# A change to a kernel

A Trainium2 kernel in raw Bass. Each change is traced through the code before it is run; then its result is given, and at the end why.

## The inputs

From the reference program:

~~~python
kernel_name = 'mk_flamingo_gated_d1_seqx_r2_c07e27'
~~~

The reference program's inputs, by name, type and shape:

~~~text
x: float32 [32, 100, 512]
ctx_1024: float32 [32, 722, 512]
g_xattn: float32 [1]
g_ffn: float32 [1]
L0_xattn_wq: float32 [512, 512]
L0_xattn_bq: float32 [512]
L0_xattn_wk: float32 [512, 512]
L0_xattn_bk: float32 [512]
L0_xattn_wv: float32 [512, 512]
L0_xattn_bv: float32 [512]
L0_xattn_wo: float32 [512, 512]
L0_xattn_bo: float32 [512]
L0_ffn_g_info: float32 [12, 2, 512]
L0_ffn_W_qkv: float32 [512, 1536]
L0_ffn_W_proj: float32 [512, 512]
L0_ffn_b_proj: float32 [512]
~~~

## The kernel

This version passes the check below. Parts that the changes do not touch are left out, as marked.

~~~python
from contextlib import ExitStack
import numpy as np
import concourse.bass as bass
from concourse import mybir
F32 = mybir.dt.float32
F32R = mybir.dt.float32r
ALU = mybir.AluOpType
ACT = mybir.ActivationFunctionType
AX = mybir.AxisListType
P = 128
B, S, D = 32, 100, 512
C = 722
H, HD = 16, 32
KT = D // P
HPT = P // HD
REG = 5
ROWS = B * S
EPS = 1e-5
LOGIT_SCALE = HD ** -0.5
THRESHOLD = 0.9
MASKED = -1e30
class Tally:
    def __init__(self, sem, base=0):
        self.sem, self.base, self.n = sem, base, 0
    def done(self, instruction):
        instruction.then_inc(self.sem, 1)
        self.n += 1
    def wait(self, engine, back=0):
        engine.wait_ge(self.sem, self.base + (self.n - back))
class Memory:
    def __init__(self, nc, ctx, prefix):
        self.nc, self.ctx, self.prefix = nc, ctx, prefix
    def sb(self, name, shape, dt=F32):
        return self.ctx.enter_context(self.nc.sbuf_tensor(self.prefix + name, shape, dt))
    def ps(self, name, shape):
        return self.ctx.enter_context(self.nc.psum_tensor(self.prefix + name, shape, F32))
    def sem(self, name):
        return self.ctx.enter_context(self.nc.semaphore(self.prefix + name))
def f32(ap):
    return ap.bitcast(F32)
def repeated(ap, dim, times):
    shape = list(ap.shape)
    shape[dim] = times
    return ap.broadcast_to(shape)
def row_of(vector, partitions):
    return repeated(vector.rearrange("(a n) -> a n", a=1), 0, partitions)
def three_products(pe, out, left_hi, left_lo, right_hi, right_lo, first, last):
    pe.matmul(out, left_hi, right_hi, start=first, stop=False)
    pe.matmul(out, left_hi, right_lo, start=False, stop=False)
    return pe.matmul(out, left_lo, right_hi, start=False, stop=last)
GB = 4
GROUPS = B // GB
GS = GB * S
def stage_queries(nc, x, wq, bq, ident_dram, q_parts):
    with ExitStack() as ctx:
        m = Memory(nc, ctx, "q_")
        ident = m.sb("ident", [P, P])
# ... lines 58 to 67 left out
        bank = [m.ps(f"bank{i}", [P, 512]) for i in range(8)]
# ... lines 69 to 79 left out
        def _(sp):
            sp.dma_start(rows[:], x_groups[0]).then_inc(rows_in, 16)
            sp.dma_start(w_raw[:], wq.rearrange("(k p) n -> p k n", p=P)).then_inc(loaded, 16)
            sp.dma_start(bias[:], bq.rearrange("(k p) -> p k", p=P), allow_slow_non_contiguous=True).then_inc(loaded, 16)
            sp.dma_start(ident[:], ident_dram).then_inc(loaded, 16)
            def store(g):
                sp.wait_ge(q_hi_ready, g * KT + KT)
                sp.wait_ge(q_lo_ready, g * KT + KT)
                for part, t in enumerate((q_hi, q_lo)):
                    dst = q_parts[part].rearrange("(k p) n -> p k n", p=P)
                    sp.dma_start(dst[:, :, bass.ds(g * GS, GS)], f32(t[:])).then_inc(stored, 16)
            with sp.Fori(0, GROUPS - 1) as g:
                sp.wait_ge(normed_ready, g + 1)
                sp.dma_start(rows[:], x_groups[g + 1]).then_inc(rows_in, 16)
                store(g)
            store(GROUPS - 1)
            sp.wait_ge(stored, 32 * GROUPS)
        @block.vector
        def _(dve):
            dve.memset(eps[:], EPS).then_inc(eps_set, 1)
            dve.wait_ge(loaded, 48)
            dve.wait_ge(w_split, 1)
            dve.tensor_tensor(w_lo[:], w_raw[:], w_hi[:], ALU.subtract).then_inc(w_split, 1)
            STEPS = GB + GB + 1
            def normalise(g):
                step = Tally(dve_step, g * STEPS)
                dve.wait_ge(rows_in, g * 16 + 16)
                for r in range(GB):
                    step.done(dve.bn_stats(stats[:, r, :], rows[:, r, :]))
                step.wait(dve)
                dve.sem_inc(stats_seen, 1)
                for r in range(GB):
                    step.done(dve.bn_aggr(moments[:, r, :], stats[:, r, :]))
                dve.wait_ge(act_std, g + 1)
                step.done(dve.reciprocal(rstd[:], std[:]))
                step.wait(dve)
                for r in range(GB):
                    last = dve.tensor_scalar(normed[:, r, :], rows[:, r, :], moments[:, r, 0:1],
                                             rstd[:, r:r + 1], ALU.subtract, ALU.mult)
                last.then_inc(normed_ready, 1)
            def split_rows(g):
                for k in range(KT):
                    dve.wait_ge(xt_hi_ready, g * KT + k + 1)
                    dve.tensor_tensor(xt_lo[:, k, :], turned[k][:, 0:GS], xt_hi[:, k, :],
                                      ALU.subtract).then_inc(xt_lo_ready, 1)
            def split_queries(g):
                for k in range(KT):
                    dve.wait_ge(q_hi_ready, g * KT + k + 1)
                    dve.scalar_tensor_tensor(q_lo[:, k, :], product[k][:, 0:GS], bias[:, k:k + 1],
                                             q_hi[:, k, :], ALU.add, ALU.subtract).then_inc(q_lo_ready, 1)
            normalise(0)
            split_rows(0)
            with dve.Fori(0, GROUPS - 1) as g:
                normalise(g + 1)
                split_queries(g)
                split_rows(g + 1)
            split_queries(GROUPS - 1)
        @block.scalar
        def _(act):
            act.wait_ge(loaded, 48)
            act.activation(w_hi[:], w_raw[:], ACT.Copy).then_inc(w_split, 1)
            act.wait_ge(eps_set, 1)
            def roots(g):
                act.wait_ge(dve_step, g * (2 * GB + 1) + 2 * GB)
                act.activation(std[:], moments[:, :, 1], ACT.Sqrt, bias=eps[0:S, :]).then_inc(act_std, 1)
            def split_rows(g):
                for k in range(KT):
                    act.wait_ge(turned_ready, g * KT + k + 1)
                    act.activation(xt_hi[:, k, :], turned[k][:, 0:GS], ACT.Copy).then_inc(xt_hi_ready, 1)
            def split_queries(g, stores_before):
                for k in range(KT):
                    act.wait_ge(product_ready, g * KT + k + 1)
                    if k == 0 and stores_before:
                        act.wait_ge(stored, g * 32)
                    act.activation(q_hi[:, k, :], product[k][:, 0:GS], ACT.Identity,
                                   bias=bias[:, k:k + 1]).then_inc(q_hi_ready, 1)
            roots(0)
            split_rows(0)
            roots(1)
            split_queries(0, False)
            split_rows(1)
            with act.Fori(1, GROUPS - 1) as g:
                roots(g + 1)
                split_queries(g, True)
                split_rows(g + 1)
            split_queries(GROUPS - 1, True)
        @block.tensor
        def _(pe):
            pe.wait_ge(loaded, 48)
            def turn(g):
                pe.wait_ge(normed_ready, g + 1)
                for k in range(KT):
                    for r in range(GB):
                        last = pe.transpose(turned[k][:, r * S:(r + 1) * S],
                                            normed[:, r, k * P:(k + 1) * P], ident[0:S, 0:S])
                    last.then_inc(turned_ready, 1)
            def project(g):
                pe.wait_ge(xt_lo_ready, g * KT + KT)
                for n in range(KT):
                    for k in range(KT):
                        cols = slice(n * P, (n + 1) * P)
                        last = three_products(pe, product[n][:, 0:GS], w_hi[:, k, cols], w_lo[:, k, cols],
                                              xt_hi[:, k, :], xt_lo[:, k, :], k == 0, k == KT - 1)
                    last.then_inc(product_ready, 1)
            turn(0)
            pe.wait_ge(w_split, 2)
            project(0)
            turn(1)
            with pe.Fori(1, GROUPS - 1) as g:
                pe.wait_ge(q_lo_ready, g * KT)
                project(g)
                turn(g + 1)
            pe.wait_ge(q_lo_ready, (GROUPS - 1) * KT)
            project(GROUPS - 1)
CT = -(-C // P)
CPAD = CT * P
C_LAST = C - (CT - 1) * P
HALF = (C // 2 + 1) // 2 * 2
HALVES = (slice(0, HALF), slice(HALF, C))
MAX_HALVES = (slice(0, HALF), slice(C - HALF, C))
STACK = 3 * HD
SROWS = STACK + H
VW = 2 * HD + 2
HG = 4
PR = 4
FRONT = [("values", 0), ("peak", 0), ("peak", 1), ("values", 1), ("peak", 2), ("peak", 3), ("peak", 4),
         ("values", 2), ("peak", 5), ("peak", 6), ("peak", 7), ("values", 3), ("peak", 8), ("peak", 9),
         ("peak", 10), ("values", 4), ("peak", 11), ("peak", 12), ("peak", 13), ("values", 5),
         ("peak", 14), ("peak", 15)]
TURNS = [("turn", t) for t in range(CT)]
KEYS = [("keys", n) for n in range(2 * KT)]
KEYS_AFTER = {2: 0, 4: 1, 6: 2, 8: 3, 10: 4, 11: 5, 13: 6, 15: 7}
TURNS_AFTER = {0: (0, 1, 2), 1: (3, 4, 5)}
def batch_plan(with_next):
    plan = list(FRONT) + [("shift", 0)]
    for h in range(H + 2):
        if h < H:
            plan.append(("scores", h))
        if with_next:
            plan += [("turn", t) for t in TURNS_AFTER.get(h, ())]
            if h in KEYS_AFTER:
                plan.append(("keys", KEYS_AFTER[h]))
        if h >= 2:
            plan.append(("mix", h - 2))
    return plan
A_USES = CT + CT + 2 * KT
A_FIRST = CT + 2 * KT
def work_use(kind, index, b):
    if kind == "values":
        return index, A_FIRST + b * A_USES + index
    at = index if kind == "turn" else CT + index
    return (at, at) if b is None else (CT + at, A_FIRST + b * A_USES + CT + at)
def stage_cross(nc, context, wk, bk, wv, bv, ident_dram, neg_ident_dram, q_parts, attn):
    with ExitStack() as ctx:
        m = Memory(nc, ctx, "c_")
        ident = m.sb("ident", [P, P])
        neg_ident = m.sb("neg_ident", [H, H])
        rows = m.sb("rows", [P, CT, D])
        wk_hi, wk_lo = m.sb("wk_hi", [P, KT, D], F32R), m.sb("wk_lo", [P, KT, D], F32R)
        wv_hi, wv_lo = m.sb("wv_hi", [P, KT, D], F32R), m.sb("wv_lo", [P, KT, D], F32R)
        key_bias = m.sb("key_bias", [P, KT])
        value_bias = m.sb("value_bias", [S, D])
        ct_hi, ct_lo = m.sb("ct_hi", [P, KT, C], F32R), m.sb("ct_lo", [P, KT, C], F32R)
        k_hi = [m.sb(f"k_hi{i}", [P, C], F32R) for i in range(2)]
        k_lo = [m.sb(f"k_lo{i}", [P, C], F32R) for i in range(2)]
        k_stack = m.sb("k_stack", [SROWS, H, CPAD], F32R)
        q_stack = m.sb("q_stack", [SROWS, H, S], F32R)
        v = m.sb("v", [P, CT, H, VW], F32R)
        peak = m.sb("peak", [S, H])
        prob = [m.sb(f"prob{i}", [P, CT, S]) for i in range(2)]
        p_hi = [m.sb(f"p_hi{i}", [P, CT, S], F32R) for i in range(PR)]
        p_lo = [m.sb(f"p_lo{i}", [P, CT, S], F32R) for i in range(PR)]
        mixed = m.sb("mixed", [S, H, VW])
        joined = m.sb("joined", [S, H, HD])
        inv_sum = m.sb("inv_sum", [S, H])
# ... lines 255 to 257 left out
        pair = [m.ps(f"pair{i}", [P, 2, 512]) for i in range(2)]
        mix = [m.ps(f"mix{i}", [P, 512]) for i in range(2)]
        shift_bank = mix[0][:, 384:384 + S]
        consts_in, w_in, w_hi_done, w_lo_done = m.sem("consts_in"), m.sem("w_in"), m.sem("w_hi_done"), m.sem("w_lo_done")
        cleared = m.sem("cleared")
        rows_in, q_in = m.sem("rows_in"), m.sem("q_in")
        k_in = [m.sem(f"k_in{n}") for n in range(KT)]
        work_full, work_hi, work_lo = m.sem("work_full"), m.sem("work_hi"), m.sem("work_lo")
        peak_full, peak_done = m.sem("peak_full"), m.sem("peak_done")
        shift_full, shift_done = m.sem("shift_full"), m.sem("shift_done")
        scores_full, exp_hi_done, exp_done = m.sem("scores_full"), m.sem("exp_hi_done"), m.sem("exp_done")
        p_lo_done, mix_done = m.sem("p_lo_done"), m.sem("mix_done")
        mixed_done, finish, out_ready, stored = m.sem("mixed_done"), m.sem("finish"), m.sem("out_ready"), m.sem("stored")
        block = ctx.enter_context(nc.Block())
        def c_rows(t):
            return P if t < CT - 1 else C_LAST
        @block.sync
        def _(sp):
            sp.dma_start(ident[:], ident_dram).then_inc(consts_in, 16)
            sp.dma_start(neg_ident[:], neg_ident_dram).then_inc(consts_in, 16)
            sp.dma_start(key_bias[:], bk.rearrange("(k p) -> p k", p=P), allow_slow_non_contiguous=True).then_inc(consts_in, 16)
            sp.dma_start(value_bias[:], row_of(bv, S)).then_inc(consts_in, 16)
            sp.dma_start(raw_w, wk.rearrange("(k p) n -> p k n", p=P)).then_inc(w_in, 16)
            sp.wait_ge(w_hi_done, 1)
            sp.wait_ge(w_lo_done, 1)
            sp.dma_start(raw_w, wv.rearrange("(k p) n -> p k n", p=P)).then_inc(w_in, 16)
            sp.wait_ge(w_hi_done, 2)
            sp.wait_ge(w_lo_done, 2)
            def load_rows(b):
                whole = (CT - 1) * P
                sp.dma_start(rows[:, 0:CT - 1, :], context[b, 0:whole, :].rearrange("(t p) d -> p t d", p=P)
                             ).then_inc(rows_in, 16)
                sp.dma_start(rows[0:C_LAST, CT - 1, :], context[b, whole:C, :]).then_inc(rows_in, 16)
            def stack_queries(b):
                for n, part in enumerate((0, 0, 1)):
                    src = q_parts[part].rearrange("(h d) n -> d h n", d=HD)[:, :, bass.ds(b * S, S)]
                    sp.dma_start(f32(q_stack[n * HD:(n + 1) * HD, :, :]), src).then_inc(q_in, 16)
            def stack_keys(n):
                for j in range(HPT):
                    for place, part in enumerate((k_hi, k_lo, k_hi)):
                        sp.dma_start(f32(k_stack[place * HD:(place + 1) * HD, n * HPT + j, 0:C]),
                                     f32(part[n % 2][j * HD:(j + 1) * HD, :])).then_inc(k_in[n], 16)
            load_rows(0)
            sp.wait_ge(cleared, 2)
            stack_queries(0)
            for n in range(KT):
                sp.wait_ge(work_lo, CT + 2 * n + 2)
                stack_keys(n)
            with sp.Fori(0, B - 1) as b:
                sp.wait_ge(work_full, A_FIRST - 2 * KT + b * A_USES)
                load_rows(b + 1)
                for n in range(KT):
                    use = work_use("keys", 2 * n + 1, b)[1]
                    sp.wait_ge(work_lo, use + 1)
                    stack_keys(n)
                sp.wait_ge(scores_full, b * H + H)
                stack_queries(b + 1)
                sp.wait_ge(out_ready, b + 1)
                sp.dma_start(attn[bass.ds(b * S, S), :], out_rows[:]).then_inc(stored, 16)
            sp.wait_ge(out_ready, B)
            sp.dma_start(attn[(B - 1) * S:B * S, :], out_rows[:]).then_inc(stored, 16)
            sp.wait_ge(stored, 16 * B)
        @block.gpsimd
        def _(pool):
            fills = [(k_stack[:, :, C:CPAD], 0.0), (k_stack[STACK:SROWS, :, 0:C], 1.0),
                     (v[:, CT - 1, :, :], 0.0), (v[0:C_LAST, CT - 1, :, 2 * HD:2 * HD + 1], 1.0),
                     (v[:, 0:CT - 1, :, 2 * HD + 1:VW], 0.0), (v[:, 0:CT - 1, :, 2 * HD:2 * HD + 1], 1.0)]
            for n, (part, value) in enumerate(fills):
                if n:
                    pool.wait_ge(cleared, n)
                pool.memset(f32(part), value).then_inc(cleared, 1)
        @block.scalar
        def _(act):
            for n, w in enumerate((wk_hi, wv_hi)):
                act.wait_ge(w_in, 16 * n + 16)
                act.activation(w[:], raw_w, ACT.Copy).then_inc(w_hi_done, 1)
            act.wait_ge(consts_in, 64)
            act.wait_ge(cleared, 6)
            def emit(kind, i, b):
                if kind in ("values", "turn", "keys"):
                    local, use = work_use(kind, i, b)
                    bank = work[local % 2]
                    act.wait_ge(work_full, use + 1)
                    if kind == "values":
                        r = c_rows(i)
                        ins = act.activation(v[0:r, i, :, 0:HD],
                                             bank[0:r, :].rearrange("p (h d) -> p h d", d=HD), ACT.Copy)
                    elif kind == "turn":
                        r = c_rows(i)
                        ins = act.activation(ct_hi[:, :, i * P:i * P + r],
                                             bank[:, 0:KT * r].rearrange("p (k c) -> p k c", k=KT), ACT.Copy)
                    else:
                        n, half = divmod(i, 2)
                        if half == 0 and not (b is None and n < 2):
                            before = (n + 2) % KT
                            times = 0 if b is None else b + 1
                            act.wait_ge(k_in[before], (times + (1 if n >= 2 else 0)) * 16 * 3 * HPT)
                        cols = HALVES[half]
                        ins = act.activation(k_hi[n % 2][:, cols], bank[:, 0:cols.stop - cols.start],
                                             ACT.Identity, bias=key_bias[:, n:n + 1])
                    ins.then_inc(work_hi, 1)
                elif kind == "scores":
                    act.wait_ge(scores_full, b * H + i + 1)
                    logits = pair[i % 2][:, :, 0:CT // 2 * S]
                    if i >= PR:
                        act.wait_ge(mix_done, b * H + i - PR + 1)
                    act.activation(p_hi[i % PR][:, :, :].rearrange("p (a t) s -> p a (t s)", a=2), logits,
                                   ACT.Exp).then_inc(exp_hi_done, 1)
                    if i >= 2:
                        act.wait_ge(p_lo_done, b * H + i - 1)
                    act.activation(prob[i % 2][:, :, :].rearrange("p (a t) s -> p a (t s)", a=2), logits,
                                   ACT.Exp).then_inc(exp_done, 1)
            for kind, i in TURNS + KEYS:
                emit(kind, i, None)
            with act.Fori(0, B - 1) as b:
                for kind, i in batch_plan(True):
                    emit(kind, i, b)
            for kind, i in batch_plan(False):
                emit(kind, i, B - 1)
        @block.vector
        def _(dve):
            for n, (hi, lo) in enumerate(((wk_hi, wk_lo), (wv_hi, wv_lo))):
                dve.wait_ge(w_hi_done, n + 1)
                dve.tensor_tensor(lo[:], raw_w, hi[:], ALU.subtract).then_inc(w_lo_done, 1)
            dve.wait_ge(consts_in, 64)
            dve.wait_ge(cleared, 6)
            FINISH = 3
            def emit(kind, i, b):
                if kind in ("values", "turn", "keys"):
                    local, use = work_use(kind, i, b)
                    bank = work[local % 2]
                    dve.wait_ge(work_hi, use + 1)
                    if kind == "values":
                        r = c_rows(i)
                        ins = dve.tensor_tensor(v[0:r, i, :, HD:2 * HD],
                                                bank[0:r, :].rearrange("p (h d) -> p h d", d=HD),
                                                v[0:r, i, :, 0:HD], ALU.subtract)
                    elif kind == "turn":
                        r = c_rows(i)
                        cols = slice(i * P, i * P + r)
                        ins = dve.tensor_tensor(ct_lo[:, :, cols],
                                                bank[:, 0:KT * r].rearrange("p (k c) -> p k c", k=KT),
                                                ct_hi[:, :, cols], ALU.subtract)
                    else:
                        n, half = divmod(i, 2)
                        cols = HALVES[half]
                        ins = dve.scalar_tensor_tensor(k_lo[n % 2][:, cols], bank[:, 0:cols.stop - cols.start],
                                                       key_bias[:, n:n + 1], k_hi[n % 2][:, cols],
                                                       ALU.add, ALU.subtract)
                    ins.then_inc(work_lo, 1)
                elif kind == "peak":
                    dve.wait_ge(peak_full, b * H + i + 1)
                    dve.tensor_reduce(peak[:, i:i + 1], pair[i % 2][0:S, :, 0:HALF], AX.XY, ALU.max
                                      ).then_inc(peak_done, 1)
                elif kind == "shift":
                    dve.wait_ge(shift_full, b + 1)
                    dve.tensor_tensor(q_stack[STACK:SROWS, :, :],
                                      repeated(shift_bank[0:H, :].unsqueeze(1), 1, H),
                                      repeated(neg_ident[:].unsqueeze(2), 2, S), ALU.mult
                                      ).then_inc(shift_done, 1)
                elif kind == "scores":
                    dve.wait_ge(exp_done, b * H + i + 1)
                    if i >= PR:
                        dve.wait_ge(mix_done, b * H + i - PR + 1)
                    dve.tensor_tensor(p_lo[i % PR][:], prob[i % 2][:], p_hi[i % PR][:], ALU.subtract
                                      ).then_inc(p_lo_done, 1)
                elif kind == "mix" and i % HG == HG - 1:
                    g = i // HG
                    dve.wait_ge(mix_done, b * H + i + 1)
                    dve.tensor_copy(mixed[:, g * HG:(g + 1) * HG, :],
                                    mix[g % 2][0:S, 0:HG * VW].rearrange("p (h w) -> p h w", w=VW)
                                    ).then_inc(mixed_done, 1)
            def finish_rows(b, stored_before):
                step = Tally(finish, b * FINISH)
                dve.wait_ge(mixed_done, b * (H // HG) + H // HG)
                step.done(dve.tensor_tensor(joined[:], mixed[:, :, 0:HD], mixed[:, :, HD:2 * HD], ALU.add))
                step.done(dve.reciprocal(inv_sum[:], mixed[:, :, 2 * HD]))
                step.wait(dve)
                if stored_before:
                    dve.wait_ge(stored, b * 16)
                step.done(dve.tensor_tensor(out_rows[:], joined[:], repeated(inv_sum[:].unsqueeze(2), 2, HD),
                                            ALU.mult))
                step.wait(dve)
                dve.tensor_tensor(out_rows[:], out_rows[:],
                                  value_bias[:].rearrange("p (h d) -> p h d", d=HD), ALU.add
                                  ).then_inc(out_ready, 1)
            for kind, i in TURNS + KEYS:
                emit(kind, i, None)
            for kind, i in batch_plan(True):
                emit(kind, i, 0)
            finish_rows(0, False)
            with dve.Fori(1, B - 1) as b:
                for kind, i in batch_plan(True):
                    emit(kind, i, b)
                finish_rows(b, True)
            for kind, i in batch_plan(False):
                emit(kind, i, B - 1)
            finish_rows(B - 1, True)
        @block.tensor
        def _(pe):
            pe.wait_ge(consts_in, 64)
            pe.wait_ge(w_lo_done, 2)
            pe.wait_ge(cleared, 6)
            def emit(kind, i, b):
                if kind in ("values", "turn", "keys"):
                    local, use = work_use(kind, i, b)
                    bank = work[local % 2]
                    if not (b is None and local < 2):
                        pe.wait_ge(work_lo, use - 1)
                        pe.wait_ge(work_hi, use - 1)
                    if kind == "turn":
                        if i == 0:
                            pe.wait_ge(rows_in, 32 if b is None else b * 32 + 64)
                        r = c_rows(i)
                        for k in range(KT):
                            last = pe.transpose(bank[:, k * r:(k + 1) * r], rows[0:r, i, k * P:(k + 1) * P],
                                                ident[0:r, 0:r])
                    elif kind == "keys":
                        n, half = divmod(i, 2)
                        cols = HALVES[half]
                        if n == 0:
                            tile_end = -(-cols.stop // P)
                            pe.wait_ge(work_lo, work_use("turn", tile_end - 1, b)[1] + 1)
                        for k in range(KT):
                            wcols = slice(n * P, (n + 1) * P)
                            last = three_products(pe, bank[:, 0:cols.stop - cols.start], wk_hi[:, k, wcols],
                                                  wk_lo[:, k, wcols], ct_hi[:, k, cols], ct_lo[:, k, cols],
                                                  k == 0, k == KT - 1)
                    else:
                        r = c_rows(i)
                        cols = slice(i * P, i * P + r)
                        for k in range(KT):
                            last = three_products(pe, bank[0:r, :], ct_hi[:, k, cols], ct_lo[:, k, cols],
                                                  wv_hi[:, k, :], wv_lo[:, k, :], k == 0, k == KT - 1)
                    last.then_inc(work_full, 1)
                elif kind == "peak":
                    if i == 0:
                        pe.wait_ge(q_in, b * 48 + 48)
                    if i % HPT == 0:
                        pe.wait_ge(k_in[i // HPT], (b + 1) * 16 * 3 * HPT)
                    if i >= 2:
                        pe.wait_ge(peak_done, b * H + i - 1)
                    for bank, cols in enumerate(MAX_HALVES):
                        last = pe.matmul(pair[i % 2][0:S, bank, 0:HALF], q_stack[0:STACK, i, :],
                                         k_stack[0:STACK, i, cols], start=True, stop=True)
                    last.then_inc(peak_full, 1)
                elif kind == "shift":
                    pe.wait_ge(peak_done, b * H + H)
                    pe.transpose(shift_bank[0:H, :], peak[:], ident[0:S, 0:S]).then_inc(shift_full, 1)
                elif kind == "scores":
                    if i == 0:
                        pe.wait_ge(shift_done, b + 1)
                    if i >= 2:
                        pe.wait_ge(exp_done, b * H + i - 1)
                    for t in range(CT):
                        col = t % (CT // 2) * S
                        last = pe.matmul(pair[i % 2][:, t // (CT // 2), col:col + S],
                                         k_stack[:, i, t * P:(t + 1) * P], q_stack[:, i, :],
                                         start=True, stop=True)
                    last.then_inc(scores_full, 1)
                elif kind == "mix":
                    g, at = divmod(i, HG)
                    if i == 0:
                        pe.wait_ge(work_lo, work_use("values", CT - 1, b)[1] + 1)
                    if at == 0 and g >= 2:
                        pe.wait_ge(mixed_done, b * (H // HG) + g - 1)
                    pe.wait_ge(p_lo_done, b * H + i + 1)
                    for t in range(CT):
                        for part in (p_hi, p_lo):
                            last = pe.matmul(mix[g % 2][0:S, at * VW:(at + 1) * VW], part[i % PR][:, t, :],
                                             v[:, t, i, :], start=(t == 0 and part is p_hi),
                                             stop=(t == CT - 1 and part is p_lo))
                    last.then_inc(mix_done, 1)
            for kind, i in TURNS + KEYS:
                emit(kind, i, None)
            with pe.Fori(0, B - 1) as b:
                for kind, i in batch_plan(True):
                    emit(kind, i, b)
            for kind, i in batch_plan(False):
                emit(kind, i, B - 1)
TILES = ROWS // P
X1_STEPS = 4
SIM_STEPS = 6
def stage_rows(nc, x, attn, g_xattn, wo, bo, g_info, w_qkv, ident_dram, x1_dram, qkv_dram, sim_dram):
    with ExitStack() as ctx:
        m = Memory(nc, ctx, "r_")
        ident = m.sb("ident", [P, P])
        raw = [m.sb(f"raw{i}", [P, KT, D]) for i in range(2)]
        w_hi = [m.sb(f"w_hi{i}", [P, KT, D], F32R) for i in range(4)]
        w_lo = [m.sb(f"w_lo{i}", [P, KT, D], F32R) for i in range(4)]
        gate, gate_bias = m.sb("gate", [P, 1]), m.sb("gate_bias", [P, D])
        guide, guide_sq = m.sb("guide", [P, D]), m.sb("guide_sq", [P, D])
# ... lines 550 to 575 left out
        def _(sp):
            sp.dma_start(ident[:], ident_dram).then_inc(consts_in, 16)
            sp.dma_start(gate[:], row_of(g_xattn, P)).then_inc(consts_in, 16)
            sp.dma_start(gate_bias[:], row_of(bo, P)).then_inc(consts_in, 16)
            sp.dma_start(guide[:], repeated(g_info[0, 0:1, :], 0, P)).then_inc(consts_in, 16)
            for n in range(4):
                if n >= 2:
                    sp.wait_ge(w_hi_done, n - 1)
                    sp.wait_ge(w_lo_done, n - 1)
                src = wo if n == 0 else w_qkv[:, (n - 1) * D:n * D]
                sp.dma_start(raw[n % 2][:], src.rearrange("(k p) n -> p k n", p=P)).then_inc(w_in[n % 2], 16)
                if n == 1:
                    sp.dma_start(a_rows[:], attn[0:P, :]).then_inc(a_in, 16)
                    sp.dma_start(x_rows[:], x[0:P, :]).then_inc(x_in, 16)
            def load(t):
                sp.wait_ge(a_turned, t)
                sp.dma_start(a_rows[:], attn[bass.ds(t * P, P), :]).then_inc(a_in, 16)
                sp.wait_ge(x1_ready, t)
                sp.dma_start(x_rows[:], x[bass.ds(t * P, P), :]).then_inc(x_in, 16)
            def store_x1(t):
                sp.wait_ge(x1_ready, t + 1)
                sp.dma_start(x1_dram[bass.ds(t * P, P), :], x1[:]).then_inc(x1_stored, 16)
            def store_qkv(t):
                sp.wait_ge(sim_ready, t + 1)
                sp.dma_start(sim_dram[bass.ds(t * P, P), :], sim[:]).then_inc(sim_stored, 16)
                sp.wait_ge(q_out, t + 1)
                sp.wait_ge(kv_out, 2 * t + 2)
                sp.dma_start(qkv_dram[bass.ds(t * P, P), :], qkv[:].rearrange("p a n -> p (a n)")
                             ).then_inc(qkv_stored, 16)
            store_x1(0)
            load(1)
            with sp.Fori(0, TILES - 2) as t:
                store_x1(t + 1)
                load(t + 2)
                store_qkv(t)
            store_x1(TILES - 1)
            store_qkv(TILES - 2)
            store_qkv(TILES - 1)
            sp.wait_ge(x1_stored, 16 * TILES)
            sp.wait_ge(qkv_stored, 16 * TILES)
            sp.wait_ge(sim_stored, 16 * TILES)
# ... lines 617 to 625 left out
            def split_attn(t):
                act.wait_ge(a_turned, t + 1)
                act.activation(at_hi[:], turned_a[:], ACT.Copy).then_inc(a_hi, 1)
            def root(t):
                act.wait_ge(x1_step, t * X1_STEPS + X1_STEPS - 1)
                act.activation(std[:], moments[:, 1:2], ACT.Sqrt, bias=eps[:]).then_inc(act_std, 1)
            def split_normed(t):
                act.wait_ge(n_turned, t + 1)
                act.activation(nt_hi[:], turned_x[:], ACT.Copy).then_inc(n_hi, 1)
# ... lines 635 to 645 left out
            def query_root(t):
                act.wait_ge(sim_step, t * SIM_STEPS + 2)
                act.activation(q_norm[:, 0, :], sq_sum[:], ACT.Sqrt).then_inc(q_root, 1)
# ... lines 649 to 683 left out
            def split_attn(t):
                dve.wait_ge(a_hi, t + 1)
                dve.tensor_tensor(at_lo[:], turned_a[:], at_hi[:], ALU.subtract).then_inc(a_lo, 1)
# ... lines 687 to 744 left out
        def _(pe):
# ... lines 746 to 762 left out
            def project(n):
                for k in range(KT):
                    last = three_products(pe, product[n][:], nt_hi[:, k, :], nt_lo[:, k, :], w_hi[n + 1][:, k, :],
                                          w_lo[n + 1][:, k, :], k == 0, k == KT - 1)
                last.then_inc(q_full if n == 0 else kv_full, 1)
            def project_all(t, follows, attn_between):
                pe.wait_ge(n_lo, t + 1)
# ... lines 770 to 790 left out
QR = S + REG
def stage_self(nc, qkv_dram, sim_dram, x1_dram, class_dram, g_ffn, w_proj, b_proj, ident_dram, fold_dram, out):
    with ExitStack() as ctx:
        m = Memory(nc, ctx, "s_")
        ident, fold = m.sb("ident", [P, P]), m.sb("fold", [QR, S])
# ... lines 796 to 805 left out
        values = m.sb("values", [S, D])
# ... lines 807 to 817 left out
        scores = m.ps("scores", [P, HPT, 512])
# ... lines 819 to 832 left out
        LOGIT_STEPS = 3
        @block.sync
        def _(sp):
            sp.dma_start(sim[:], sim_dram.rearrange("(b s) a -> b (s a)", s=S)).then_inc(sim_in, 16)
            sp.dma_start(ident[:], ident_dram).then_inc(consts_in, 16)
            sp.dma_start(fold[:], fold_dram).then_inc(consts_in, 16)
            sp.dma_start(gate[:], row_of(g_ffn, P)).then_inc(consts_in, 16)
# ... lines 840 to 845 left out
            def load_classes(b):
                sp.dma_start(key_class[:], repeated(class_dram[bass.ds(b, 1), 0:S], 0, QR)).then_inc(class_in, 16)
                sp.dma_start(query_class[:], class_dram[bass.ds(b, 1), :].rearrange("a (q c) -> (a q) c", c=1),
                             allow_slow_non_contiguous=True).then_inc(class_in, 16)
            def load_values(b):
                sp.dma_start(values[:], qkv_dram[bass.ds(b * S, S), 2 * D:3 * D]).then_inc(v_in, 16)
            def load_x1(b):
                sp.dma_start(x1[:], x1_dram[bass.ds(b * S, S), :]).then_inc(x1_in, 16)
# ... lines 854 to 882 left out
        def turn_use(b, n):
            return turned[n % 2]
        @block.scalar
        def _(act):
            act.wait_ge(consts_in, 80)
            act.activation(w_hi[:], raw[:], ACT.Copy).then_inc(w_split, 1)
            act.activation(gate[:], gate[:], ACT.Tanh).then_inc(act_setup, 1)
            def queries(b):
                act.wait_ge(q_turned, b + 1)
                act.activation(qt[:], turned[0][:, 0:KT * QR].rearrange("p (k s) -> p k s", k=KT), ACT.Copy,
                               scale=LOGIT_SCALE).then_inc(qt_done, 1)
            def exponentials(b):
                act.wait_ge(logit_step, b * LOGIT_STEPS + LOGIT_STEPS)
                act.activation(prob[:].rearrange("p a m s -> p (a m s)"),
                               logits[:].rearrange("p a m s -> p (a m s)"), ACT.Exp).then_inc(exp_done, 1)
            def turn_back(b):
                for n in (0, 2):
                    act.wait_ge(p_turned, b * HPT + n + 1)
                    act.activation(pt[:, n * HPT:(n + 1) * HPT, :],
                                   turned[n % 2][0:S, 0:HPT * QR].rearrange("p (j q) -> p j q", j=HPT), ACT.Copy
                                   ).then_inc(pt_act, 1)
            def mix_parts(b):
                act.wait_ge(o_turned, b + 1)
                act.activation(ot_hi[:], turned[0][:, 0:KT * S].rearrange("p (k s) -> p k s", k=KT), ACT.Copy
                               ).then_inc(ot_hi_done, 1)
            queries(0)
            exponentials(0)
            with act.Fori(0, B - 1) as b:
                turn_back(b)
                queries(b + 1)
                mix_parts(b)
                exponentials(b + 1)
            turn_back(B - 1)
            mix_parts(B - 1)
        @block.vector
        def _(dve):
# ... lines 919 to 945 left out
            step.wait(dve)
            def keys(b):
                dve.wait_ge(k_turned, b + 1)
                dve.tensor_copy(kt[:], turned[1][:, 0:KT * S].rearrange("p (k s) -> p k s", k=KT)
# ... lines 950 to 972 left out
            def turn_back(b):
                for n in (1, 3):
                    dve.wait_ge(p_turned, b * HPT + n + 1)
                    dve.tensor_copy(pt[:, n * HPT:(n + 1) * HPT, :],
                                    turned[n % 2][0:S, 0:HPT * QR].rearrange("p (j q) -> p j q", j=HPT)
# ... lines 978 to 1019 left out
        def _(pe):
            pe.wait_ge(consts_in, 80)
            pe.wait_ge(ends_step, 3)
            pe.transpose(mix_bank[0:1, 0:B], ends[:, 0:1], ident[0:B, 0:B])
            pe.transpose(mix_bank[0:1, B:2 * B], ends[:, 1:2], ident[0:B, 0:B]).then_inc(ends_turned, 1)
            pe.wait_ge(ends_step, 5)
            pe.matmul(proj_bank[0:B, 0:2], ones[:], low_high[:], start=True, stop=True).then_inc(ends_turned, 1)
            pe.wait_ge(ends_step, 6)
            pe.wait_ge(w_split, 2)
# ... lines 1029 to 1049 left out
            def turn_probs(b):
                pe.wait_ge(exp_done, b + 1)
                for n in range(HPT):
# ... lines 1053 to 1059 left out
                    last.then_inc(p_turned, 1)
            def mix(b):
                pe.wait_ge(v_in, 16 * b + 16)
                pe.wait_ge(pt_act, 2 * b + 2)
                pe.wait_ge(pt_dve, 2 * b + 2)
                for n in range(HPT):
                    for k in range(KT):
                        cols = slice((k * HPT + n) * HD, (k * HPT + n + 1) * HD)
                        last = pe.matmul(mix_bank[0:QR, cols], pt[:, n * KT + k, :], values[:, cols],
                                         start=True, stop=True)
                last.then_inc(mix_full, 1)
            def fold_mix(b):
                pe.wait_ge(mixed_done, b + 1)
                for k in range(KT):
                    last = pe.matmul(turned[0][:, k * S:(k + 1) * S], mixed[:, k * P:(k + 1) * P], fold[:],
                                     start=True, stop=True)
                last.then_inc(o_turned, 1)
            def project(b, follows):
# ... lines 1078 to 1084 left out
            def body(b, follows):
                if follows:
                    pe.wait_ge(ot_lo_done, b)
                turn_probs(b)
                mix(b)
                turn_qk(b + 1)
                score(b + 1, True)
                fold_mix(b)
                project(b, follows)
            turn_qk(0)
            score(0, False)
            body(0, False)
            with pe.Fori(1, B - 1) as b:
                body(b, True)
            pe.wait_ge(ot_lo_done, B - 1)
            turn_probs(B - 1)
            mix(B - 1)
            fold_mix(B - 1)
            project(B - 1, True)
def flamingo_block(nc, x, ctx_1024, g_xattn, g_ffn, wq, bq, wk, bk, wv, bv, wo, bo, g_info, w_qkv, w_proj, b_proj,
                   ident, neg_ident, fold, out):
    q_parts = nc.dram_tensor("q_parts", [2, D, ROWS], F32).ap()
    attn = nc.dram_tensor("attn", [ROWS, D], F32).ap()
    x1 = nc.dram_tensor("x1", [ROWS, D], F32).ap()
    qkv = nc.dram_tensor("qkv", [ROWS, 3 * D], F32).ap()
    sim = nc.dram_tensor("sim", [ROWS, 1], F32).ap()
    classes = nc.dram_tensor("classes", [B, QR], F32).ap()
    x_rows = x.rearrange("b s d -> (b s) d")
    stage_queries(nc, x, wq, bq, ident, q_parts)
    stage_cross(nc, ctx_1024, wk, bk, wv, bv, ident, neg_ident, q_parts, attn)
    stage_rows(nc, x_rows, attn, g_xattn, wo, bo, g_info, w_qkv, ident, x1, qkv, sim)
    stage_self(nc, qkv, sim, x1, classes, g_ffn, w_proj, b_proj, ident, fold, out.rearrange("b s d -> (b s) d"))
INPUTS = ["x", "ctx_1024", "g_xattn", "g_ffn", "L0_xattn_wq", "L0_xattn_bq", "L0_xattn_wk", "L0_xattn_bk",
          "L0_xattn_wv", "L0_xattn_bv", "L0_xattn_wo", "L0_xattn_bo", "L0_ffn_g_info", "L0_ffn_W_qkv",
          "L0_ffn_W_proj", "L0_ffn_b_proj"]
def kernel(**inputs):
    import concourse.bacc as bacc
    from concourse.bass_utils import run_bass_kernel_spmd
    fold = np.zeros((QR, S), np.float32)
    for q in range(S):
        fold[q, q] = 0.5 if q < REG else 1.0
    for q in range(REG):
        fold[S + q, q] = 0.5
    arrays = {name: np.ascontiguousarray(inputs[name]) for name in INPUTS}
    arrays |= {"ident": np.eye(P, dtype=np.float32), "neg_ident": -np.eye(H, dtype=np.float32),
               "fold": fold}
    nc = bacc.Bacc("TRN2", target_bir_lowering=False, num_devices=1)
    args = [nc.dram_tensor(f"in_{name}", a.shape, mybir.dt.from_np(a.dtype), kind="ExternalInput").ap()
            for name, a in arrays.items()]
    out = nc.dram_tensor("out", (B, S, D), F32, kind="ExternalOutput").ap()
    flamingo_block(nc, *args, out)
    result = run_bass_kernel_spmd(nc, [{f"in_{name}": a for name, a in arrays.items()}], core_ids=[0])
    return result.results[0]["out"]
~~~

## The check

Each version is built for the chip and then run in the instruction-level simulator with its race detector on. The run must end, and the outputs must be finite and agree with the reference within bounds. A version can fail by a data race, a semaphore race, a deadlock, NaN or inf, wrong values, a read of memory that it has not written, or a refusal by the build. The simulator fills memory that was never written with NaN and refuses most reads of bytes that still belong to an earlier tile.

## Change 1, to the kernel above

~~~diff
--- before.py
+++ after.py
@@ -198,29 +198,42 @@
 HALVES = (slice(0, HALF), slice(HALF, C))
 MAX_HALVES = (slice(0, HALF), slice(C - HALF, C))
 STACK = 3 * HD
-SROWS = STACK + H
+SROWS = STACK + HPT
 VW = 2 * HD + 2
 HG = 4
 PR = 4
-FRONT = [("values", 0), ("peak", 0), ("peak", 1), ("values", 1), ("peak", 2), ("peak", 3), ("peak", 4),
-         ("values", 2), ("peak", 5), ("peak", 6), ("peak", 7), ("values", 3), ("peak", 8), ("peak", 9),
-         ("peak", 10), ("values", 4), ("peak", 11), ("peak", 12), ("peak", 13), ("values", 5),
-         ("peak", 14), ("peak", 15)]
-TURNS = [("turn", t) for t in range(CT)]
-KEYS = [("keys", n) for n in range(2 * KT)]
-KEYS_AFTER = {2: 0, 4: 1, 6: 2, 8: 3, 10: 4, 11: 5, 13: 6, 15: 7}
-TURNS_AFTER = {0: (0, 1, 2), 1: (3, 4, 5)}
+V_PARTS, K_PARTS = 4, 2
+PARTS = {"values": V_PARTS, "keys": K_PARTS}
+def front_plan():
+    plan, peaks = [], 0
+    parts = [(t, p) for t in range(CT) for p in range(V_PARTS)]
+    for n, (t, p) in enumerate(parts):
+        plan.append(("values", t, p))
+        while peaks < H and peaks * len(parts) < n * H:
+            plan.append(("peak", peaks, 0))
+            peaks += 1
+            if peaks % HPT == 2 and peaks > HPT:
+                plan.append(("shift", peaks // HPT - 1, 0))
+    plan += [("peak", n, 0) for n in range(peaks, H)]
+    return plan
+FIRST_TURNS = [("turn", t, 0) for t in range(CT)]
+FIRST_KEYS = [("keys", n, p) for n in range(2 * KT) for p in range(K_PARTS)]
+TURNS_AFTER = {0: (0, 1), 1: (2, 3), 2: (4, 5)}
+KEYS_AFTER = {3: ((0, 0), (0, 1)), 4: ((1, 0),), 5: ((1, 1),), 6: ((2, 0),), 7: ((2, 1),), 8: ((3, 0),),
+              9: ((3, 1), (4, 0)), 10: ((4, 1),), 11: ((5, 0),), 12: ((5, 1),), 13: ((6, 0),), 14: ((6, 1),),
+              15: ((7, 0), (7, 1))}
 def batch_plan(with_next):
-    plan = list(FRONT) + [("shift", 0)]
+    plan = front_plan()
     for h in range(H + 2):
         if h < H:
-            plan.append(("scores", h))
+            plan.append(("scores", h, 0))
+        if h == 0:
+            plan.append(("shift", KT - 1, 0))
         if with_next:
-            plan += [("turn", t) for t in TURNS_AFTER.get(h, ())]
-            if h in KEYS_AFTER:
-                plan.append(("keys", KEYS_AFTER[h]))
+            plan += [("turn", t, 0) for t in TURNS_AFTER.get(h, ())]
+            plan += [("keys", n, p) for n, p in KEYS_AFTER.get(h, ())]
         if h >= 2:
-            plan.append(("mix", h - 2))
+            plan.append(("mix", h - 2, 0))
     return plan
 A_USES = CT + CT + 2 * KT
 A_FIRST = CT + 2 * KT
@@ -233,7 +246,7 @@
     with ExitStack() as ctx:
         m = Memory(nc, ctx, "c_")
         ident = m.sb("ident", [P, P])
-        neg_ident = m.sb("neg_ident", [H, H])
+        neg_ident = m.sb("neg_ident", [HPT, HPT])
         rows = m.sb("rows", [P, CT, D])
         wk_hi, wk_lo = m.sb("wk_hi", [P, KT, D], F32R), m.sb("wk_lo", [P, KT, D], F32R)
         wv_hi, wv_lo = m.sb("wv_hi", [P, KT, D], F32R), m.sb("wv_lo", [P, KT, D], F32R)
@@ -333,7 +346,9 @@
                 act.activation(w[:], raw_w, ACT.Copy).then_inc(w_hi_done, 1)
             act.wait_ge(consts_in, 64)
             act.wait_ge(cleared, 6)
-            def emit(kind, i, b):
+            def emit(kind, i, part, b):
+                if part < PARTS.get(kind, 1) - 1:
+                    return
                 if kind in ("values", "turn", "keys"):
                     local, use = work_use(kind, i, b)
                     bank = work[local % 2]
@@ -367,13 +382,13 @@
                         act.wait_ge(p_lo_done, b * H + i - 1)
                     act.activation(prob[i % 2][:, :, :].rearrange("p (a t) s -> p a (t s)", a=2), logits,
                                    ACT.Exp).then_inc(exp_done, 1)
-            for kind, i in TURNS + KEYS:
-                emit(kind, i, None)
+            for kind, i, part in FIRST_TURNS + FIRST_KEYS:
+                emit(kind, i, part, None)
             with act.Fori(0, B - 1) as b:
-                for kind, i in batch_plan(True):
-                    emit(kind, i, b)
-            for kind, i in batch_plan(False):
-                emit(kind, i, B - 1)
+                for kind, i, part in batch_plan(True):
+                    emit(kind, i, part, b)
+            for kind, i, part in batch_plan(False):
+                emit(kind, i, part, B - 1)
         @block.vector
         def _(dve):
             for n, (hi, lo) in enumerate(((wk_hi, wk_lo), (wv_hi, wv_lo))):
@@ -382,7 +397,9 @@
             dve.wait_ge(consts_in, 64)
             dve.wait_ge(cleared, 6)
             FINISH = 3
-            def emit(kind, i, b):
+            def emit(kind, i, part, b):
+                if part < PARTS.get(kind, 1) - 1:
+                    return
                 if kind in ("values", "turn", "keys"):
                     local, use = work_use(kind, i, b)
                     bank = work[local % 2]
@@ -410,9 +427,9 @@
                     dve.tensor_reduce(peak[:, i:i + 1], pair[i % 2][0:S, :, 0:HALF], AX.XY, ALU.max
                                       ).then_inc(peak_done, 1)
                 elif kind == "shift":
-                    dve.wait_ge(shift_full, b + 1)
-                    dve.tensor_tensor(q_stack[STACK:SROWS, :, :],
-                                      repeated(shift_bank[0:H, :].unsqueeze(1), 1, H),
+                    dve.wait_ge(shift_full, b * KT + i + 1)
+                    dve.tensor_tensor(q_stack[STACK:SROWS, i * HPT:(i + 1) * HPT, :],
+                                      repeated(shift_bank[0:HPT, :].unsqueeze(1), 1, HPT),
                                       repeated(neg_ident[:].unsqueeze(2), 2, S), ALU.mult
                                       ).then_inc(shift_done, 1)
                 elif kind == "scores":
@@ -441,28 +458,28 @@
                 dve.tensor_tensor(out_rows[:], out_rows[:],
                                   value_bias[:].rearrange("p (h d) -> p h d", d=HD), ALU.add
                                   ).then_inc(out_ready, 1)
-            for kind, i in TURNS + KEYS:
-                emit(kind, i, None)
-            for kind, i in batch_plan(True):
-                emit(kind, i, 0)
+            for kind, i, part in FIRST_TURNS + FIRST_KEYS:
+                emit(kind, i, part, None)
+            for kind, i, part in batch_plan(True):
+                emit(kind, i, part, 0)
             finish_rows(0, False)
             with dve.Fori(1, B - 1) as b:
-                for kind, i in batch_plan(True):
-                    emit(kind, i, b)
+                for kind, i, part in batch_plan(True):
+                    emit(kind, i, part, b)
                 finish_rows(b, True)
-            for kind, i in batch_plan(False):
-                emit(kind, i, B - 1)
+            for kind, i, part in batch_plan(False):
+                emit(kind, i, part, B - 1)
             finish_rows(B - 1, True)
         @block.tensor
         def _(pe):
             pe.wait_ge(consts_in, 64)
             pe.wait_ge(w_lo_done, 2)
             pe.wait_ge(cleared, 6)
-            def emit(kind, i, b):
+            def emit(kind, i, part, b):
                 if kind in ("values", "turn", "keys"):
                     local, use = work_use(kind, i, b)
                     bank = work[local % 2]
-                    if not (b is None and local < 2):
+                    if part == 0 and not (b is None and local < 2):
                         pe.wait_ge(work_lo, use - 1)
                         pe.wait_ge(work_hi, use - 1)
                     if kind == "turn":
@@ -475,10 +492,10 @@
                     elif kind == "keys":
                         n, half = divmod(i, 2)
                         cols = HALVES[half]
-                        if n == 0:
+                        if n == 0 and part == 0:
                             tile_end = -(-cols.stop // P)
                             pe.wait_ge(work_lo, work_use("turn", tile_end - 1, b)[1] + 1)
-                        for k in range(KT):
+                        for k in range(part * KT // K_PARTS, (part + 1) * KT // K_PARTS):
                             wcols = slice(n * P, (n + 1) * P)
                             last = three_products(pe, bank[:, 0:cols.stop - cols.start], wk_hi[:, k, wcols],
                                                   wk_lo[:, k, wcols], ct_hi[:, k, cols], ct_lo[:, k, cols],
@@ -486,10 +503,11 @@
                     else:
                         r = c_rows(i)
                         cols = slice(i * P, i * P + r)
-                        for k in range(KT):
+                        for k in range(part * KT // V_PARTS, (part + 1) * KT // V_PARTS):
                             last = three_products(pe, bank[0:r, :], ct_hi[:, k, cols], ct_lo[:, k, cols],
                                                   wv_hi[:, k, :], wv_lo[:, k, :], k == 0, k == KT - 1)
-                    last.then_inc(work_full, 1)
+                    if part == PARTS.get(kind, 1) - 1:
+                        last.then_inc(work_full, 1)
                 elif kind == "peak":
                     if i == 0:
                         pe.wait_ge(q_in, b * 48 + 48)
@@ -502,12 +520,17 @@
                                          k_stack[0:STACK, i, cols], start=True, stop=True)
                     last.then_inc(peak_full, 1)
                 elif kind == "shift":
-                    pe.wait_ge(peak_done, b * H + H)
-                    pe.transpose(shift_bank[0:H, :], peak[:], ident[0:S, 0:S]).then_inc(shift_full, 1)
+                    pe.wait_ge(peak_done, b * H + (i + 1) * HPT)
+                    if i >= 1:
+                        pe.wait_ge(shift_done, b * KT + i)
+                    pe.transpose(shift_bank[0:HPT, :], peak[:, i * HPT:(i + 1) * HPT], ident[0:S, 0:S]
+                                 ).then_inc(shift_full, 1)
                 elif kind == "scores":
-                    if i == 0:
-                        pe.wait_ge(shift_done, b + 1)
-                    if i >= 2:
+                    if i % HPT == 0:
+                        pe.wait_ge(shift_done, b * KT + i // HPT + 1)
+                    if i < 2:
+                        pe.wait_ge(peak_done, b * H + H - 1 + i)
+                    else:
                         pe.wait_ge(exp_done, b * H + i - 1)
                     for t in range(CT):
                         col = t % (CT // 2) * S
@@ -523,18 +546,18 @@
                         pe.wait_ge(mixed_done, b * (H // HG) + g - 1)
                     pe.wait_ge(p_lo_done, b * H + i + 1)
                     for t in range(CT):
-                        for part in (p_hi, p_lo):
-                            last = pe.matmul(mix[g % 2][0:S, at * VW:(at + 1) * VW], part[i % PR][:, t, :],
-                                             v[:, t, i, :], start=(t == 0 and part is p_hi),
-                                             stop=(t == CT - 1 and part is p_lo))
+                        for p in (p_hi, p_lo):
+                            last = pe.matmul(mix[g % 2][0:S, at * VW:(at + 1) * VW], p[i % PR][:, t, :],
+                                             v[:, t, i, :], start=(t == 0 and p is p_hi),
+                                             stop=(t == CT - 1 and p is p_lo))
                     last.then_inc(mix_done, 1)
-            for kind, i in TURNS + KEYS:
-                emit(kind, i, None)
+            for kind, i, part in FIRST_TURNS + FIRST_KEYS:
+                emit(kind, i, part, None)
             with pe.Fori(0, B - 1) as b:
-                for kind, i in batch_plan(True):
-                    emit(kind, i, b)
-            for kind, i in batch_plan(False):
-                emit(kind, i, B - 1)
+                for kind, i, part in batch_plan(True):
+                    emit(kind, i, part, b)
+            for kind, i, part in batch_plan(False):
+                emit(kind, i, part, B - 1)
 TILES = ROWS // P
 X1_STEPS = 4
 SIM_STEPS = 6
@@ -1126,7 +1149,7 @@
     for q in range(REG):
         fold[S + q, q] = 0.5
     arrays = {name: np.ascontiguousarray(inputs[name]) for name in INPUTS}
-    arrays |= {"ident": np.eye(P, dtype=np.float32), "neg_ident": -np.eye(H, dtype=np.float32),
+    arrays |= {"ident": np.eye(P, dtype=np.float32), "neg_ident": -np.eye(HPT, dtype=np.float32),
                "fold": fold}
     nc = bacc.Bacc("TRN2", target_bir_lowering=False, num_devices=1)
     args = [nc.dram_tensor(f"in_{name}", a.shape, mybir.dt.from_np(a.dtype), kind="ExternalInput").ap()
~~~

### Trace

1. Hunks in order.
- Constants: `SROWS` goes from 112 to 96+4=100. `front_plan`, `TURNS_AFTER`, `KEYS_AFTER` and `batch_plan` reorder the work. Values run in 4 parts, keys in 2, and the shift in 4 groups; shift 3 sits after scores 0.
- `neg_ident` becomes [4,4], here and in the host array.
- ACT and DVE `emit` take `part` and act only on the last one.
- The DVE shift counts `shift_full` per group and writes 4 heads of `q_stack` rows 96..99 from `shift_bank[0:4]`.
- The loops are renamed to match.
- PE: the `work` waits move to part 0, the k range is split, and `work_full` is raised on the last part.
- PE shift: waits on `peak_done`, then `shift_done`, and transposes 4 columns of `peak`.
- PE scores: per-group `shift_done`, plus `peak_done` for heads 0 and 1.
- The mix loop variable becomes `p`.

2. Are the shift algebra and shapes right? Group i writes `q_stack[96+j, 4i+h, s]` as shift[j,s]·neg_ident[j,h], which is -peak of head 4i+j where j=h and zero elsewhere. The ones rows of `k_stack[STACK:SROWS, :, 0:C]` now number 4, so each logit gets exactly one -peak. The transpose takes [100,4] to [4,100]. The DVE operation has one PSUM input and one SBUF input, both starting at partition 0, and its output starts at 96. All are legal.

3. Front plan by hand. There are 24 value parts, and a peak is added while 24·peaks < 16n. n=0 adds none, n=1 adds peak 0, n=2 peak 1, n=4 peak 2, and n=23 (368>360) peak 15. Shifts follow at counts 6, 10 and 14, giving shifts 0, 1 and 2. PE shift 0 waits `peak_done` 16b+4; DVE serves peaks 0..5 before its shift 0, so no cycle forms. Shift 1 waits for one more `shift_done`, which DVE raised earlier in its list. Shift 3 waits `peak_done` 16b+16 and `shift_done` 4b+3, both from earlier entries. No deadlock appears here.

4. Split accumulation. Does anything clear the bits of an open group? Values t uses `work[t%2]`; peaks use `pair` and shifts use `mix[0]`, all other banks. Value parts run strictly in sequence, and `start` is `k == 0` only in part 0. Keys parts 0 and 1 are also consecutive among uses of `work`: (0,0),(0,1),(1,0) up to (7,1). `work_full` rises once per use, so its counts still match `work_use`.

5. Does SP overwrite `k_stack` while scores still read it? `stack_keys(n)` waits for `work_lo` of keys 2n+1. Their last parts come at h=5, 9, 12 and 15, each after the scores of heads 4n..4n+3 in PE order. MATMULs complete in program order, as the Trainium skill's TensorE page states. Closed. Keys 0 at h=3 wait for turn 2, and keys 1 at h=4 wait for turn 5; the turns are issued at h=0..2.

6. `pair` reuse: scores 0 writes `pair[0]`, last read by peak 14, and waits `peak_done` 16b+15. Scores 1 waits 16b+16 for peak 15. From head 2 on, `exp_done` guards it. Closed. The `q_stack` shift rows of group i are read by scores 4i, which wait `shift_done` 4b+i+1. Closed. DVE rewrites them in the next batch only after that batch's peaks, which follow the old scores in PE order.

7. `shift_bank` is `mix[0][:, 384:384 + S]`, so it shares one 2 KiB bank with mix groups 0 and 2 (columns 0..263). Shift 0 of a batch against the old group 2 copy: PE waits `peak_done` from peaks that DVE runs after that copy. Ordered.

8. Now the other direction: can mix 0 write `mix[0]` while DVE still reads `shift_bank` for shift 3? The DVE list runs ("scores",0), ("shift",3). Its `p_lo_done` 16b+1 is raised by scores 0, before shift 3. PE mix 0 waits only `work_lo` of the values and `pe.wait_ge(p_lo_done, b * H + i + 1)`, that is 16b+1. Neither covers shift 3.
   - Middle batch, plan with next: PE order is scores 0, shift 3, turns 0 and 1, scores 1, turns 2 and 3, scores 2, turns 4 and 5, mix 0. Turn 2 waits `work_lo` ≥ use-1, meaning turn 0 is done on DVE. DVE does turn 0 after shift 3. Ordered, through the turns.
   - Last batch, b=31, `batch_plan(False)`: no turns. PE order is scores 0, shift 3, scores 1, scores 2, mix 0. Scores 2 waits `exp_done` 497, raised by ACT before DVE's `p_lo` of head 0. Mix 0 waits `p_lo_done` 497. The first wait needing all four shifts is scores 12, at `shift_done` 128, long after.

9. Does another chain close it? ACT scores 1 needs only `scores_full`; ACT scores 2 waits `p_lo_done` 497, again before shift 3. The `mixed_done` wait applies only for g≥2. Nothing orders them. On timing, DVE begins shift 3 right after raising 497, since its `shift_full` is probably already met; the same increment releases mix 0. DVE reads partitions 0..3, columns 384..483, while PE writes partitions 0..99, columns 0..65, of the same bank and quadrant. The columns are disjoint, so values alone would not be hurt, but the Trainium skill's PSUM page says two engines on one bank and quadrant collide even at disjoint columns.

10. The old kernel had the whole shift before scores 0, which waited `shift_done`, so every mix came after it. That protection went when shift 3 moved behind scores 0.

11. Remaining places. `peak` columns: DVE's next-batch write of peak 12 follows its own wait for shift 3's `shift_full`. The mix variable renamed `p` does not shadow `part`. ACT's `k_in` guard is unaffected. These hold.

12. Forecast: the one fault is the unordered PSUM bank access in the last batch, mix 0 against DVE's shift 3 read, released by the same increment and so likely to overlap. The remaining doubt is whether the detector works by bank or by bytes. A data race is expected.

Verdict before the run: it fails with a data race (chance of passing: 22 in 100).

### Result

The version failed with a data race.

~~~text
PsumBankConflict: PSUM bank conflict (core 0): PE WRITE(c_mix0) and the earlier DVE READ(c_mix0) both use PSUM bank 6, partitions 0-31, and nothing orders them: the earlier instruction is DVE instruction #2197 and engine PE is only synchronized with DVE instructions through #2196.
Prior Instruction I-1538 : DVE TensorTensor wait:S[c_shift_full]>=128 out=[dt.float32r@c_q_stack_set+154800:[[1600, 4], [1, 400]]] in=[dt.float32@c_mix0_set+384:[[512, 4], [0, 4], [1, 100]], dt.float32@c_neg_ident_set:[[4, 4], [1, 4], [0, 100]]] op=AluOpType.mult  update:S[c_shift_done]++1
Current Instruction I-2652 :  PE Matmult wait:S[c_p_lo_done]>=497 out=[dt.float32@c_mix0_set:[[512, 100], [1, 66]]] in=[dt.float32r@c_v_set:[[6336, 128], [1, 66]], dt.float32r@c_p_hi0_set:[[600, 128], [1, 100]]] start_tensor_calc=True stop_tensor_calc=False tile_size=(128, 128) tile_position=(0, 0) 
~~~

## Trying a fix

Step 8 found this: for b=31, PE mix 0 (I-2652, released by `c_p_lo_done` at 497) is unordered with DVE's shift 3 read of `c_mix0` (I-1538, #2197). The repair must make mix 0 wait for all four shifts of its batch.

~~~diff
--- before.py
+++ after.py
@@ -543,4 +543,5 @@
                     if i == 0:
                         pe.wait_ge(work_lo, work_use("values", CT - 1, b)[1] + 1)
+                        pe.wait_ge(shift_done, b * KT + KT)
                     if at == 0 and g >= 2:
                         pe.wait_ge(mixed_done, b * (H // HG) + g - 1)
~~~

Mix 0 now waits for `shift_done` at 4b+4, which is 128 in the last batch, so DVE's read of bank 6 is finished before PE writes there. No cycle arises: PE issues shift 3 before mix 0, and DVE needs only scores 0 and that transpose to reach it. Middle batches gain a wait already met through the turns. A later ordering fault hidden by this stop is the remaining risk, and it looks small. Chance of passing: 92 in 100.

The patched version passed the check.

The run confirms that PE's wait for all four shifts removes the conflict and that no fault hidden behind it fails this check; the patched version was not run on a chip. The patch cures the fault and keeps the whole change. It gives up only the overlap of mix 0 with shift 3 in the last batch, since the turns already ordered the two elsewhere.

## Why change 1 failed

The rule is in the message and on the Trainium skill's PSUM page: two engines must not use one bank and quadrant at once, disjoint columns included. Before the change, the wait of scores 0 for the one whole shift protected the bank, because every mix follows scores 0 on PE. A chip would be harmed if the two accesses overlap: the page reports `PSUM_COLLISION` and mostly wrong data for the colliding reader.

The trace in hindsight. The forecast before the run of change 1 was right. Steps 8 and 9 decided it: they found the last batch, the shared increment and the lack of turns.

The last sentence of step 8 holds only for waits on `shift_done` itself. As a claim about order it is false: mix 1 waits for `p_lo_done` at 498, which DVE raises after shift 3, so PE is ordered behind the read from mix 1 on, and mix 0 alone is exposed.

One phrase in step 9 is false: "so values alone would not be hurt". The PSUM page says that a colliding reader mostly gets wrong data, even with disjoint columns.

Step 9's "probably already met" is a guess about timing, which no run shows. The result settles the doubt in step 12: the detector goes by bank and partitions, since columns 384..483 and 0..65 share no bytes. Step 3's shifts after 6, 10 and 14 peaks hold when recounted, as do step 7's 264 mix columns. No second fault showed when the patched version was run.

To carry over. When an instruction that reads a PSUM bank is moved behind a semaphore increment that used to imply it, look for another engine's write to that bank released by that increment, and repeat the check for the last trip, where prefetch work and its waits are absent.
